# Causal masking of the row-maximum pass: from PE mask matmuls to a masked DVE reduction

A Trainium2 kernel in raw Bass, reviewed for correctness before it was run.

## The reference

~~~python
import numpy as np
import jax
import jax.numpy as jnp
def _softmax(x, axis=-1):
    return jax.nn.softmax(x, axis=axis)
def _gelu(x):
    return jax.nn.gelu(x, approximate=True)
def _silu(x):
    return jax.nn.silu(x)
def _sigmoid(x):
    return jax.nn.sigmoid(x)
def _layernorm(x, axis=-1, eps=1e-05):
    m = jnp.mean(x, axis=axis, keepdims=True)
    v = jnp.var(x, axis=axis, keepdims=True)
    return (x - m) / jnp.sqrt(v + eps)
def _scatter_add(tgt, idx, src, axis=0):
    return tgt.at[idx].add(src)
def _segment_sum(src, seg, n):
    return jax.ops.segment_sum(src, seg, n)
kernel_name = 'mk_recurrent_d1_jaxref_r4_e15d0d'
def setup_inputs(seed: int=0):
    np.random.seed(seed)
    _w = jnp.asarray
    def _L0_attn_setup():
        import jax, jax.numpy as jnp
        import numpy as np
        import math
        N_EMBD = 256
        N_HEAD = 16
        HEAD_DIM = N_EMBD // N_HEAD
        BLOCK_SIZE = 512
        ROPE_BASE = 10000.0
        B, T = (4, 512)
        def _rope_cache(n_pos):
            theta = 1.0 / ROPE_BASE ** (jnp.arange(0, HEAD_DIM, 2, dtype=jnp.float32) / HEAD_DIM)
            idx_theta = jnp.arange(n_pos, dtype=jnp.float32)[:, None] * theta[None, :]
            return (jnp.cos(idx_theta), jnp.sin(idx_theta))
        def _apply_rope(x):
            cos, sin = _rope_cache(x.shape[1])
            cos = cos[None, :, None, :]
            sin = sin[None, :, None, :]
            xs = x.reshape(*x.shape[:-1], HEAD_DIM // 2, 2)
            x0, x1 = (xs[..., 0], xs[..., 1])
            out = jnp.stack([x0 * cos - x1 * sin, x1 * cos + x0 * sin], axis=-1)
            return out.reshape(x.shape)
        key = jax.random.key(seed)
        ks = jax.random.split(key, 5)
        x = jax.random.normal(ks[0], (B, T, N_EMBD), dtype=jnp.float32)
        s1 = 1.0 / math.sqrt(N_EMBD)
        W_attn = jax.random.uniform(ks[1], (N_EMBD, 3 * N_EMBD), jnp.float32, -s1, s1)
        b_attn = jax.random.uniform(ks[2], (3 * N_EMBD,), jnp.float32, -s1, s1)
        W_proj = jax.random.uniform(ks[3], (N_EMBD, N_EMBD), jnp.float32, -s1, s1)
        b_proj = jax.random.uniform(ks[4], (N_EMBD,), jnp.float32, -s1, s1)
        return {'x': x, 'W_attn': W_attn, 'b_attn': b_attn, 'W_proj': W_proj, 'b_proj': b_proj}
    _L0_attn_in = _L0_attn_setup()
    def _L0_ffn_setup():
        import jax, jax.numpy as jnp
        import numpy as np
        DIM = 256
        HIDDEN = 768
        SCALE = 1.0 / 127.0
        def _dequant(w_int, dtype):
            return w_int.astype(dtype) * jnp.asarray(SCALE, dtype)
        key = jax.random.key(seed)
        k_x, k_g, k_u, k_d = jax.random.split(key, 4)
        x = jax.random.normal(k_x, (4, 512, DIM), dtype=jnp.float32)
        w_gate = jax.random.randint(k_g, (HIDDEN, DIM), -127, 128, dtype=jnp.int32)
        w_up = jax.random.randint(k_u, (HIDDEN, DIM), -127, 128, dtype=jnp.int32)
        w_down = jax.random.randint(k_d, (DIM, HIDDEN), -127, 128, dtype=jnp.int32)
        return {'x': x, 'w_gate': w_gate, 'w_up': w_up, 'w_down': w_down}
    _L0_ffn_in = _L0_ffn_setup()
    _d = {'L0_attn_x': _L0_attn_in['x'], 'L0_attn_W_attn': _L0_attn_in['W_attn'], 'L0_attn_b_attn': _L0_attn_in['b_attn'], 'L0_attn_W_proj': _L0_attn_in['W_proj'], 'L0_attn_b_proj': _L0_attn_in['b_proj'], 'L0_ffn_w_gate': _L0_ffn_in['w_gate'], 'L0_ffn_w_up': _L0_ffn_in['w_up'], 'L0_ffn_w_down': _L0_ffn_in['w_down']}
    _x0 = _d['L0_attn_x']
    _d['L0_attn_x'] = jax.random.normal(jax.random.fold_in(jax.random.key(seed), 1), (8, 1024, 256), dtype=_x0.dtype)
    del _x0
    return _d
def reference(L0_attn_x, L0_attn_W_attn, L0_attn_b_attn, L0_attn_W_proj, L0_attn_b_proj, L0_ffn_w_gate, L0_ffn_w_up, L0_ffn_w_down):
    def _L0_attn_ref(x, W_attn, b_attn, W_proj, b_proj):
        import jax, jax.numpy as jnp
        import numpy as np
        import math
        N_EMBD = 256
        N_HEAD = 16
        HEAD_DIM = N_EMBD // N_HEAD
        BLOCK_SIZE = 512
        ROPE_BASE = 10000.0
        B, T = (4, 512)
        def _rope_cache(n_pos):
            theta = 1.0 / ROPE_BASE ** (jnp.arange(0, HEAD_DIM, 2, dtype=jnp.float32) / HEAD_DIM)
            idx_theta = jnp.arange(n_pos, dtype=jnp.float32)[:, None] * theta[None, :]
            return (jnp.cos(idx_theta), jnp.sin(idx_theta))
        def _apply_rope(x):
            cos, sin = _rope_cache(x.shape[1])
            cos = cos[None, :, None, :]
            sin = sin[None, :, None, :]
            xs = x.reshape(*x.shape[:-1], HEAD_DIM // 2, 2)
            x0, x1 = (xs[..., 0], xs[..., 1])
            out = jnp.stack([x0 * cos - x1 * sin, x1 * cos + x0 * sin], axis=-1)
            return out.reshape(x.shape)
        Bx, Tx, C = x.shape
        qkv = jnp.einsum('btc,cd->btd', x, W_attn) + b_attn
        q, k, v = jnp.split(qkv, 3, axis=2)
        q = q.reshape(Bx, Tx, N_HEAD, HEAD_DIM).transpose(0, 2, 1, 3)
        k = k.reshape(Bx, Tx, N_HEAD, HEAD_DIM).transpose(0, 2, 1, 3)
        v = v.reshape(Bx, Tx, N_HEAD, HEAD_DIM).transpose(0, 2, 1, 3)
        q = _apply_rope(q)
        k = _apply_rope(k)
        scale = 1.0 / math.sqrt(HEAD_DIM)
        att = jnp.einsum('bhqd,bhkd->bhqk', q, k) * scale
        causal = jnp.tril(jnp.ones((Tx, Tx), dtype=bool))
        att = jnp.where(causal[None, None], att, -jnp.inf)
        att = jax.nn.softmax(att, axis=-1)
        y = jnp.einsum('bhqk,bhkd->bhqd', att, v)
        y = y.transpose(0, 2, 1, 3).reshape(Bx, Tx, C)
        return jnp.einsum('btc,cd->btd', y, W_proj) + b_proj
    def _L0_ffn_ref(x, w_gate, w_up, w_down):
        import jax, jax.numpy as jnp
        import numpy as np
        DIM = 256
        HIDDEN = 768
        SCALE = 1.0 / 127.0
        def _dequant(w_int, dtype):
            return w_int.astype(dtype) * jnp.asarray(SCALE, dtype)
        wg = _dequant(w_gate, x.dtype)
        wu = _dequant(w_up, x.dtype)
        wd = _dequant(w_down, x.dtype)
        gate = jnp.einsum('bsd,hd->bsh', x, wg)
        up = jnp.einsum('bsd,hd->bsh', x, wu)
        h = jax.nn.silu(gate) * up
        return jnp.einsum('bsh,dh->bsd', h, wd)
    x = L0_attn_x
    xn = _layernorm(x, axis=-1)
    s = _L0_attn_ref(xn, L0_attn_W_attn, L0_attn_b_attn, L0_attn_W_proj, L0_attn_b_proj)
    g = _silu(_L0_ffn_ref(xn, L0_ffn_w_gate, L0_ffn_w_up, L0_ffn_w_down))
    x = x + s * g
    return x
_drawn_inputs = setup_inputs
def setup_inputs(seed=0):
    import zlib
    import numpy as np
    out = dict(_drawn_inputs(seed))
    spreads = {}
    factors = {}
    for name, (base, spread) in spreads.items():
        noise = np.random.default_rng([zlib.crc32(name.encode()), seed]).standard_normal(out[name].shape)
        drawn = base * np.exp(spread * noise) if base else spread * noise
        out[name] = jnp.asarray(drawn.astype(out[name].dtype))
    for name, factor in factors.items():
        out[name] = (out[name] * factor).astype(out[name].dtype)
    return out
~~~

## The kernel before

This version passed the check below.

Parts that the change does not touch are left out, as marked.

~~~python
import numpy as np
import concourse.bass as bass
from concourse import mybir
from contextlib import ExitStack
B, T, C, H, D, HID = 8, 1024, 256, 16, 16, 768
P = 128
TT = T // P
GROUPS, GH = 4, 4
STEPS = 9
MIXED = 2
CH = 512
PARTS = 3
MROW = PARTS * D
TROW = MROW
MAXROW = TROW + TT
FAR = 65504.0
SIDE = 64
LEAD = 12
NST, NRING, NSET = 3, 4, 3
STACK_LOADS = 12
QK_BITS = 5
QK_SCALE = 4.0 ** QK_BITS
M_UNIT = 32768.0
QSCALE = 1.0 / 127.0
OUT_BITS = 4
OUT_UNIT = 2.0 ** OUT_BITS
EPS = 1e-5
NEG = -3.0e38
BLOCKS = [[(0, 0)], [(0, 1), (0, 3)], [(0, 2), (1, 6)], [(1, 4)], [(1, 5), (1, 7)], [(1, 0)], [(1, 1)], [(1, 2)], [(1, 3)]]
ITEMS = ('BF', 'EA', 'FF', 'FF', 'AE', 'AF', 'EA', 'EF', 'BF')
# ... lines 31 to 57 left out
SEGMENTS = item_segments()
TASKS = {
# ... lines 60 to 96 left out
SLOTS = GROUPS * STEPS
PRO_LN = [("LNS", p) for p in range(4)] + [("LNR",)] + [("LNA", tt) for tt in range(TT)]
FRONT = sorted([e for e, found in SEGMENTS.items() if all(t < 4 for t, _, _, _ in found)],
               key=lambda e: any(p for _, _, _, p in SEGMENTS[e]))
BACK = [e for e in SEGMENTS if e not in FRONT]
AHEAD = [(s, h) for s in range(STEPS, LEAD) for h in range(2)]
PRO_IN = [("TX", 0, 0), ("TX", 1, 0), ("TX", 0, 1), ("TX", 1, 1)]
PRO_QD = [("QD", 0, 0, 0), ("QD", 1, 0, 0)]
BESIDE = ([("QK", 0, which, c) for which in range(2) for c in range(2)]
# ... lines 106 to 114 left out
PRO_MX = ([("QD", 0, 1, 0)] + mx(FRONT[:1]) + [("QD", 1, 1, 0)] + mx(FRONT[1:2])
          + beside(mx(FRONT[2:]), [("QD", which, p, 1) for which in range(2) for p in range(2)], 1)
          + beside(mx(BACK + AHEAD[:1]), BESIDE, 2) + [("MT", 0)] + mx(AHEAD[1:]))
PRO = PRO_LN + PRO_IN + PRO_QD + PRO_MX
SUBS = [t for t in PRO if t[0] in ("QD", "QK")]
def maxima_at(kind, slot, half):
    return [("MX", slot, half)] if has_max(kind, slot) else []
EPI = [("YT", 3, 1), ("FT", 2), ("FT", 3), ("FP", 2), ("FP", 3)]
END_FROM = 16
END_TASKS = {
# ... lines 125 to 151 left out
LAG = {
# ... lines 153 to 157 left out
PART_OF = {"HI": "UPU", "LO": "UPU", "FP_G": "FP", "FP_X": "FP"}
# ... lines 159 to 180 left out
ORDER = {"pro": PRO, "epi": EPI}
# ... lines 182 to 204 left out
BANK = bank_uses()
HID_SCALE = 0.25 * OUT_UNIT * QSCALE ** 3
NEWTON = 3
SCALE_STEPS = 14
RSTD_STEPS = 2 + 4 * NEWTON
LN_EACH = 2 * TT + RSTD_STEPS
USES = [Tally(lambda k, t, b=b: [(t, name) for name in names_of(k, t) if BANK[k, t, name] == b])
        for b in range(NRING)]
BY = {name: Tally(lambda k, t, name=name: [t] if t[0] in name.split("+") else [])
# ... lines 214 to 246 left out
def build_program(nc, x, w_attn, b_attn, w_proj, b_proj, w_gate_t, w_up_t, w_down_t, rope_cos, rope_sin, out):
    fp32, bf16, fp16, i32 = mybir.dt.float32, mybir.dt.bfloat16, mybir.dt.float16, mybir.dt.int32
    ALU, ACT, AX = mybir.AluOpType, mybir.ActivationFunctionType, mybir.AxisListType
    parts_dram = nc.dram_tensor("parts_scratch", (2, 2, 2, P, T), fp16).ap()
    x_tiles = x.rearrange("b (t p) c -> b p t c", p=P)
    out_tiles = out.rearrange("b (t p) c -> b p t c", p=P)
    with ExitStack() as ctx:
        def sb(name, shape, dt):
            return ctx.enter_context(nc.sbuf_tensor(name, shape, dt))
        def sem(name):
            return ctx.enter_context(nc.semaphore(name))
# ... lines 258 to 268 left out
        b_dir = sb("b_dir", [P, 4], fp32)
        w_wide = sb("w_wide", [P, 2, 2, 2, 2, P], fp16)
        b_low = sb("b_low", [P, 4], fp32)
        pick = sb("pick", [P, 2, P], fp32)
        low_at = sb("low_at", [P, 2, 2 * D], fp32)
        low = sb("low", [P, 2], fp32)
        warm = sb("warm", [P, 1], fp32)
        b_qk = sb("b_qk", [P, 4], fp32)
        b_vc = sb("b_vc", [P, 2], fp32)
        b_pr = sb("b_pr", [P, C], fp32)
        ident = sb("ident", [P, P], fp32)
        ident16 = sb("ident16", [P, P], fp16)
        ident64 = sb("ident64", [P, 2, P], bf16)
        tri = sb("tri", [P, 2, P], bf16)
        parts = sb("parts", [P, 2, 2, T], fp16)
        xn = sb("xn", [P, TT, C], fp32)
        xh = sb("xh", [P, 2, T], fp16)
        xl = sb("xl", [P, 2, T], fp16)
        xh1 = sb("xh1", [P, 2, CH], fp16)
        xl1 = sb("xl1", [P, 2, CH], fp16)
        q_st = sb("q_st", [P, GROUPS, 2, T], fp16)
        k_st = sb("k_st", [P, GROUPS, 2, T], fp16)
        v_pad = sb("v_pad", [P, TT, H, D + 1], fp32)
        pexp = sb("pexp", [P, NSET * GH, CH], fp32)
        yT = sb("yT", [P, 2, CH], fp32)
        yn = sb("yn", [P, TT, C], fp32)
# ... lines 295 to 329 left out
        st = ctx.enter_context(nc.psum_tensor("st", [P, NST, CH], fp32))
        ring = ctx.enter_context(nc.psum_tensor("ring", [P, NRING, CH], fp32))
        acc = ctx.enter_context(nc.psum_tensor("acc", [P, CH], fp32))
# ... lines 333 to 366 left out
        qk_high = sem("qk_high")
        k_const = sem("k_const")
        scale_chain = sem("scale_chain")
        wmax_turned = sem("wmax_turned")
        nb_ready = sem("nb_ready")
        parts_out = [sem("q_parts_out"), sem("k_parts_out")]
        stack_in = [sem(f"stack_in{g}") for g in range(GROUPS)]
        mp_chain = sem("mp_chain")
        mrow_in = [sem(f"mrow_in{g}") for g in range(GROUPS)]
        st_ready = sem("st_ready")
        exp_done = sem("exp_done")
        tri_done = sem("tri_done")
        tri_in = sem("tri_in")
        pv_done = sem("pv_done")
        acc_out = sem("acc_out")
        yrec_ready = sem("yrec_ready")
        const0 = sem("const0")
        th_ready = sem("th_ready")
        h_full = sem("h_full")
        h_high = sem("h_high")
        h_low = sem("h_low")
        so_biased = sem("so_biased")
        so_scaled = sem("so_scaled")
        xo_in = [sem(f"xo_in{b}") for b in range(2)]
        o_ready = sem("o_ready")
# ... lines 392 to 395 left out
        block = ctx.enter_context(nc.Block())
        def turn(eng, we, wo, cos, sin, tmp, chain, base=0, scale=None):
            for dst, a, b in ((tmp[0], we, cos), (tmp[1], wo, sin), (tmp[2], wo, cos), (tmp[3], we, sin)):
                if scale is None:
# ... lines 400 to 402 left out
            last.then_inc(chain, 1)
            eng.wait_ge(chain, base + 1)
            eng.tensor_tensor(we, tmp[0], tmp[1], ALU.subtract)
            return eng.tensor_tensor(wo, tmp[2], tmp[3], ALU.add)
# ... lines 407 to 412 left out
        def rstd_steps(eng, kind, i, pause):
            base = LN_EACH * ln_number(kind, i) + 2 * TT
            def step(ins, k):
                ins.then_inc(ln_chain, 1)
                if k < 2 + 4 * NEWTON:
                    eng.wait_ge(ln_chain, base + k)
                    if pause is not None:
                        stand(eng, pause)
            eng.wait_ge(ln_chain, base)
            if pause is not None:
                stand(eng, pause)
# ... lines 424 to 426 left out
            for it in range(NEWTON):
# ... lines 428 to 431 left out
                step(eng.tensor_tensor(rstd[:, :], rstd[:, :], lnt[:, :], ALU.mult), k + 4)
        def bank(kind, task, name=""):
            return BANK[kind, task, name]
        def use(kind, i, task, name=""):
            return USES[bank(kind, task, name)].at(kind, i, (task, name))
        def wait_ready(eng, kind, i, task, name=""):
            eng.wait_ge(ring_ready[bank(kind, task, name)], use(kind, i, task, name))
        def wait_done(eng, kind, i, task, name=""):
            eng.wait_ge(ring_free[bank(kind, task, name)], use(kind, i, task, name))
        def load_stack(eng, pause, i, g, which, stores):
            stack = (q_st, k_st)[which]
# ... lines 443 to 447 left out
            for a in range(2):
                for r, part in enumerate((0, 0, 1) if which == 0 else (0, 1, 0)):
                    eng.dma_start(stack[SIDE * a + D * r:SIDE * a + D * r + D, g, :, :], parted[a, part])\
                        .then_inc(stack_in[g], 16)
        def rows_of_maxima(eng, g, heads):
            for jj in heads:
                row = SIDE * (jj // 2) + MAXROW
# ... lines 455 to 469 left out
        def _(sp):
# ... lines 471 to 530 left out
            def prologue():
# ... lines 532 to 535 left out
                sp.dma_start(cos_four[:, :], rope_cos[0:1, :].rearrange("o (t n) -> (o t) n", n=SIDE))\
                    .then_inc(w_in["rope_four"], 16)
                sp.dma_start(sin_four[:, :], rope_sin[0:1, :].rearrange("o (t n) -> (o t) n", n=SIDE))\
                    .then_inc(w_in["rope_four"], 16)
                sp.dma_start(cosb, rope_cos.rearrange("p (a n) -> p a n", a=2)).then_inc(w_in["rope"], 16)
                sp.dma_start(sinb, rope_sin.rearrange("p (a n) -> p a n", a=2)).then_inc(w_in["rope"], 16)
                sp.dma_start(w_pr[:, :, :], w_proj.rearrange("(k p) n -> p k n", p=P)).then_inc(w_in["proj"], 16)
                sp.dma_start(b_pr[:, :], b_proj.broadcast_to([P, C])).then_inc(w_in["rest"], 16)
                sp.dma_start(b_vc[:, :], b_attn[:, 2 * C:3 * C].rearrange("o (k p) -> p (o k)", p=P),
                             allow_slow_non_contiguous=True).then_inc(w_in["bias_v"], 16)
                sp.wait_ge(k_const, 5)
                lasting_rows(1, GROUPS, kr_in)
                sp.wait_ge(const_ready, 7)
                sp.dma_start(tri[64:P, :, :], tri[0:64, :, :]).then_inc(tri_in, 16)
                sp.dma_start(w_raw["gate"], w_gate_t.rearrange("(k p) n -> p k n", p=P)).then_inc(w_in["gate"], 16)
                sp.dma_start(w_raw["up"], w_up_t.rearrange("(k p) n -> p k n", p=P)).then_inc(w_in["up"], 16)
                sp.dma_start(w_raw["down"], w_down_t.rearrange("(k p) n -> p k n", p=P)).then_inc(w_in["down"], 16)
                sp.wait_ge(sub_done, SUBS.index(("QD", 1, 1, 1)) + 1)
                stand(sp, sp_stand)
                lasting_rows(0, 1, kc_in)
                store_parts("pro", 0, 0, 0)
                store_parts("pro", 0, 0, 1)
                load_stacks(0, 1, 1)
                store_parts("pro", 0, 1, 0)
                store_parts("pro", 0, 1, 1)
                wait_done(sp, "pro", 0, ("MT", 0))
# ... lines 562 to 588 left out
        def _(pe):
# ... lines 590 to 593 left out
            def scores(i, g, n, p):
# ... lines 595 to 598 left out
                for qc, kb, at in placed(n):
                    w = width(qc, kb)
                    q0 = (qc + 1) * CH - w
                    for a in range(2):
                        index = GH * (STEPS * (4 * i + g) + n) + 2 * p + a
                        if at == 0:
                            wait(pe, exp_done, index - NST + 1)
                        rows = slice(SIDE * a, SIDE * a + MAXROW + 2)
                        mm = nc.tensor.matmul(st[:, (GH * n + 2 * p + a) % NST, at:at + w],
                                              k_st[rows, g, p, kb * P:(kb + 1) * P],
                                              q_st[rows, g, p, q0:q0 + w], start=True, stop=True)
                        if at + w == CH:
                            mm.then_inc(st_ready, 1)
            def maxima(kind, i, slot, half):
                _, g, s = max_of(kind, i, slot)
                t_ring = ("MX", slot, half)
                found = SEGMENTS[s, half]
                diag = [k0 + w == (t + 1) * P for t, k0, w, _ in found]
                if (s, half) == (0, 0) and (kind, g) != ("pro", 0):
                    batch_of = 0 if kind == "pro" else i + (slot + LEAD) // SLOTS
                    pe.wait_ge(stack_in[g], 16 * STACK_LOADS * (batch_of + (g > 0)))
                whole = (kind, g) == ("pro", 0)
                if (kind, s, half) == ("pro", 0, 0) and g == 1:
                    pe.wait_ge(kr_in, 64)
                at = 0
                for k, (t, k0, w, p) in enumerate(found):
                    for a in range(2):
                        if k == 0:
                            dst, ready = take(kind, i, t_ring, a)
                        else:
                            b = bank(kind, t_ring, a)
                            dst, ready = ring[:, b, :], ring_ready[b]
                        rows = slice(SIDE * a, SIDE * a + (MROW if whole else MAXROW))
                        mm = nc.tensor.matmul(dst[:, at:at + w], q_st[rows, g, p, t * P:(t + 1) * P],
                                              k_st[rows, g, p, k0:k0 + w], start=k == 0, stop=not diag[0])
                        if not diag[0]:
                            mm.then_inc(ready, 1)
                    at += w
                if diag[0]:
                    n = len(found)
                    pitch = found[-1][2]
                    for h in range(2):
                        keys = P if whole and h == 0 else 64
                        first = pitch - P + 64 * h
                        for a in range(2):
                            b = bank(kind, t_ring, a)
                            rows = slice(SIDE * a, SIDE * a + 64)
                            tail = ring[:, b, CH - n * pitch:CH].rearrange("p (s w) -> p s w", s=n)[:, :, first:first + keys]
                            mm = nc.tensor.matmul(tail, ident64[rows, h, :], tri[rows, 0:n, 0:keys], start=False, stop=h == 1)
                            if h == 1:
                                mm.then_inc(ring_ready[b], 1)
            def values(i, g, n):
                unit = 4 * i + g
                if diagonals(n):
                    pe.wait_ge(tri_done, diag_count(unit, n))
                else:
                    pe.wait_ge(exp_done, GH * (STEPS * unit + n + 1))
                if n in (0, MIXED + 1):
                    wait(pe, acc_out, 2 * unit + (n > 0))
                found = value_blocks(n)
                for k, (m, block_) in enumerate(found):
                    qc, kb, at = placed(m)[block_]
                    w = width(qc, kb)
                    for j in range(GH):
                        mm = nc.tensor.matmul(acc[32 * j:32 * j + D + 1, CH - w:CH], v_pad[:, kb, GH * g + j, :],
                                              pexp[:, GH * (m % NSET) + j, at:at + w],
                                              start=k == 0 and n in (0, MIXED + 1),
                                              stop=k == len(found) - 1 and n in (MIXED, STEPS - 1))
                mm.then_inc(pv_done, 1)
            def products(dst, pairs):
                for k, (left, right) in enumerate(pairs):
                    mm = nc.tensor.matmul(dst, left, right, start=k == 0, stop=k == len(pairs) - 1)
                return mm
            def task(kind, i, t):
                if t[0] == "TX":
# ... lines 674 to 676 left out
                    for tt in range(4):
                        mm = nc.tensor.transpose(dst[:, tt * P:(tt + 1) * P],
                                                 xn[:, 4 * c + tt, kt * P:(kt + 1) * P], ident[:, :])
                    mm.then_inc(ready, 1)
                if t[0] == "QK":
                    _, hf_, which, c = t
# ... lines 683 to 701 left out
                if t[0] == "V":
# ... lines 703 to 705 left out
                    for tt in range(4):
                        toks = slice((4 * tq + tt) * P, (4 * tq + tt + 1) * P)
                        mm = products(dst[:, tt * P:(tt + 1) * P],
                                      [pair for kt in range(2)
                                       for pair in ((xh[:, kt, toks], w16[:, 0, kt, cols]),
                                                    (xh[:, kt, toks], w16[:, 1, kt, cols]),
                                                    (xl[:, kt, toks], w16[:, 0, kt, cols]))])
                    mm.then_inc(ready, 1)
                if t[0] in ("UPG", "UPU"):
                    _, c, m = t
# ... lines 716 to 729 left out
                if t[0] == "YT":
# ... lines 731 to 734 left out
                    for tt in range(4):
                        mm = nc.tensor.transpose(dst[:, tt * P:(tt + 1) * P], yT[:, qc, tt * P:(tt + 1) * P],
                                                 ident[:, :])
                    mm.then_inc(ready, 1)
                if t[0] == "FT":
                    tp = t[1]
# ... lines 741 to 747 left out
                    for kt in range(2):
                        for t2 in range(2):
                            mm = nc.tensor.transpose(dst[:, kt * 2 * P + t2 * P:kt * 2 * P + (t2 + 1) * P],
                                                     yn[:, 2 * tp + t2, kt * P:(kt + 1) * P], ident[:, :])
                    mm.then_inc(ready, 1)
                if t[0] == "FP":
                    tp = t[1]
                    wait_done(pe, kind, i, ("FT",) + t[1:])
                    dst, ready = take(kind, i, t)
                    for t2 in range(2):
                        toks = slice(t2 * P, (t2 + 1) * P)
                        mm = products(dst[:, t2 * C:(t2 + 1) * C],
                                      [pair for kt in range(2)
                                       for pair in ((ynT[:, tp % 2, 0, kt, toks], w_pr16[:, 0, kt, :]),
                                                    (ynT[:, tp % 2, 0, kt, toks], w_pr16[:, 1, kt, :]),
                                                    (ynT[:, tp % 2, 1, kt, toks], w_pr16[:, 0, kt, :]))])
                    mm.then_inc(ready, 1)
                if t[0] == "MT":
                    pe.wait_ge(mp_chain, 3 * BY["MT"].at(kind, i, t))
                    dst, ready = take(kind, i, t)
                    for tt in range(TT):
                        mm = nc.tensor.transpose(dst[0:2 * GH, :].bitcast(fp16)[:, tt * P:(tt + 1) * P],
                                                 mx_p[:, tt, :, :].rearrange("p j a -> p (j a)"), ident16[:, :])
                    mm.then_inc(ready, 1)
                if t[0] == "BP":
                    pe.wait_ge(bv_ready, 1)
                    pe.wait_ge(w_in["proj"], 16)
                    dst, ready = take(kind, i, t)
                    for kt in range(2):
                        mm = nc.tensor.matmul(dst[:, 0:C], bv_wide[:, kt, :], w_pr[:, kt, :], start=kt == 0, stop=kt == 1)
                    mm.then_inc(ready, 1)
            def prologue():
                pe.wait_ge(const_ready, 1)
                pe.wait_ge(scale_chain, 3)
                nc.tensor.transpose(st[0:4, 0, 0:P], w_top[:, :], ident[:, :]).then_inc(wmax_turned, 1)
                pe.wait_ge(scale_chain, 6)
                pe.wait_ge(ones_ready, 1)
                nc.tensor.matmul(st[:, 1, 0:4], ones4[:, :], diag4[:, :], start=True, stop=True)\
                    .then_inc(wmax_turned, 1)
                pe.wait_ge(b_turned, 1)
                nc.tensor.transpose(st[:, 2, 0:4], b_four[:, :], ident[0:4, 0:4]).then_inc(b_spread, 1)
                pe.wait_ge(pick_ready, 2)
                pe.wait_ge(b_dir_chain, 1)
                for p in range(2):
                    mm = nc.tensor.matmul(st[:, 1, 8 + 2 * p:10 + 2 * p], pick[:, p, :],
                                          b_qk[:, :].rearrange("p (w h) -> p w h", h=2)[:, :, 0], start=True, stop=True)
                mm.then_inc(b_spread, 1)
                for t in PRO_IN:
                    task("pro", 0, t)
                for t in PRO_QD:
                    pe.wait_ge(wide_high, 2 * t[1] + 2)
                    pe.wait_ge(wide_low, 2 * t[1] + 2)
                    task("pro", 0, t)
                pe.wait_ge(const_ready, 7)
                pe.wait_ge(tri_in, 16)
                for t in PRO_MX:
                    if t == ("MX",) + FRONT[0]:
                        pe.wait_ge(sub_done, SUBS.index(("QD", 1, 0, 0)) + 1)
                    if t == ("MX",) + FRONT[2]:
                        pe.wait_ge(sub_done, SUBS.index(("QD", 1, 1, 0)) + 1)
                    if t == ("MX",) + BACK[0]:
                        pe.wait_ge(sub_done, SUBS.index(("QD", 1, 1, 1)) + 1)
                    if t == ("V", 0, 0):
                        pe.wait_ge(w_high, 3)
                        pe.wait_ge(w_low, 3)
                    if t[0] == "MX":
                        maxima("pro", 0, t[1], t[2])
# ... lines 815 to 839 left out
        def _(act):
            def exps(i, g, n, p):
# ... lines 842 to 844 left out
                for j in (2 * p, 2 * p + 1):
                    act.wait_ge(st_ready, GH * step + j + 1)
                    nc.scalar.activation(pexp[:, GH * (n % NSET) + j, :], st[:, (GH * n + j) % NST, :], ACT.Exp,
                                         scale=1.0 / (QK_SCALE * np.sqrt(D))).then_inc(exp_done, 1)
            def copy_acc(i, g, qc):
                act.wait_ge(pv_done, STEPS * (4 * i + g) + (MIXED + 1 if qc == 0 else STEPS))
# ... lines 851 to 855 left out
            def task(kind, i, t):
# ... lines 857 to 859 left out
                if t[0] == "TX":
                    _, kt, c = t
                    if kind != "pro" and c == 1:
                        act.wait_ge(xc_done, 2 * (i + 1))
                    nc.scalar.activation(xh[:, kt, c * CH:(c + 1) * CH], src, ACT.Copy).then_inc(xh_ready, 1)
                if t[0] == "QD":
                    _, which, p, c = t
# ... lines 867 to 872 left out
                if t[0] == "QK":
# ... lines 874 to 879 left out
                    if kind == "pro":
                        k = SUBS.index(t)
                        wait(act, sub_done, k - 1)
                        nc.scalar.activation(full_of[k % 2], src, ACT.Identity, bias=bias).then_inc(ring_free[b], 1)
                if t[0] == "V":
                    _, hf_, tq = t
# ... lines 886 to 892 left out
                if t[0] == "UPU":
                    wait(act, h_full, BY["UPU"].at(kind, i, t) - 2)
                    nc.scalar.activation(ups[:, t[2] % 2, :], src, ACT.Copy, scale=HID_SCALE).then_inc(ring_free[b], 1)
                if t[0] == "DN":
                    wait_th(kind, i, t)
# ... lines 898 to 911 left out
            def prologue():
# ... lines 913 to 932 left out
                nc.scalar.activation(w16[:, 0, :, 2 * C:3 * C], w_qkv[:, :, 2 * C:3 * C], ACT.Identity,
                                     scale=unit[:, 2:3]).then_inc(w_high, 1)
                for t in parts_of("scalar", PRO_QD + PRO_MX):
                    if t == ("QD",) + PRO_QD[0][1:]:
# ... lines 937 to 945 left out
                rows_of_maxima(act, 0, (2, 3))
                act.wait_ge(sub_done, len(SUBS))
            def body(kind, i):
                for slot in range(SLOTS):
# ... lines 950 to 959 left out
                copy_acc(B - 1, GROUPS - 1, 1)
                for t in parts_of("scalar", EPI):
                    if t[0] != "FP":
                        task("epi", B, t)
            run(act, body, prologue, epilogue)
        @block.vector
        def _(dve):
            def max_take(kind, i, slot, half):
                _, g, s = max_of(kind, i, slot)
                t_ring = ("MX", slot, half)
                par = g % 2
                found = SEGMENTS[s, half]
                if found[0][0] == found[-1][0]:
                    t, k0, w, _ = found[0]
                    parts_of_bank = [(t, k0, w, [p for _, _, _, p in found])]
                else:
                    parts_of_bank = [(t, k0, w, [p]) for t, k0, w, p in found]
                for a in range(2):
                    b = bank(kind, t_ring, a)
                    wait_ready(dve, kind, i, t_ring, a)
                    at = 0
                    for t, k0, w, heads in parts_of_bank:
                        hs = slice(heads[0], heads[-1] + 1)
                        dst = mx_b[:, par, a, hs, t - 4:t - 3] if k0 else mx_a[:, par, a, hs, t:t + 1]
                        src = ring[:, b, at:at + len(heads) * w].rearrange("p (s w) -> p s w", w=w)
                        top_ = nc.vector.reduce_max(dst, src, AX.X)
                        at += len(heads) * w
                    top_.then_inc(ring_free[b], 1)
            def split_maxima(kind, i, t):
                par = t[1] % 2
                base = 3 * (BY["MT"].at(kind, i, t) - 1)
                m = mx_a[:, par, :, :, :]
                m_t = m.rearrange("p a j t -> p t (a j)")
                wait_done(dve, *last_max(kind, i, t), 1)
                nc.vector.tensor_tensor(m[:, :, :, 4:8], m[:, :, :, 4:8], mx_b[:, par, :, :, :], ALU.max)\
                    .then_inc(mp_chain, 1)
                dve.wait_ge(mp_chain, base + 1)
                if kind != "pro":
                    wait_ready(dve, *mt_before(kind, i, t))
                nc.vector.tensor_scalar(mx_p[:, :, :, 0], m_t, -1.0 / M_UNIT, None, ALU.mult).then_inc(mp_chain, 1)
                dve.wait_ge(mp_chain, base + 2)
                nc.vector.scalar_tensor_tensor(out=mx_p[:, :, :, 1], in0=m_t, scalar=-1.0 / M_UNIT,
                                               in1=mx_p[:, :, :, 0], op0=ALU.mult,
# ... lines 1003 to 1014 left out
            def task(kind, i, t):
# ... lines 1016 to 1033 left out
                if t[0] == "UPG":
                    dve.wait_ge(th_ready, BY["UPG+DN"].at(kind, i, t))
                    wait(dve, h_full, BY["UPG"].at(kind, i, t) - 2)
                    nc.vector.scalar_tensor_tensor(out=ga[:, t[2] % 2, :], in0=th[:, th_buffer(kind, t), :], scalar=1.0,
                                                   in1=src, op0=ALU.add, op1=ALU.mult).then_inc(ring_free[b], 1)
                if t[0] == "DN":
                    c, tt = t[1:3]
# ... lines 1041 to 1063 left out
                if t[0] == "BP":
                    dve.wait_ge(w_in["rest"], 16)
                    wait_ready(dve, kind, i, t)
                    nc.vector.tensor_tensor(b_pr[:, :], b_pr[:, :], src[:, 0:C], ALU.add).then_inc(bp_chain, 1)
                    dve.wait_ge(bp_chain, 1)
                    nc.vector.tensor_scalar(b_pr[:, :], b_pr[:, :], 1.0 / OUT_UNIT, None, ALU.mult)\
                        .then_inc(ring_free[b], 1)
            def weight_maxima():
                dve.wait_ge(w_in["attn"], 16)
                nc.vector.tensor_reduce(w_top[:, 0:3], w_qkv.rearrange("p k (a n) -> p a k n", a=3), AX.XY,
                                        ALU.max, apply_absolute_value=True).then_inc(scale_chain, 1)
            def scale_step(ins, count):
                ins.then_inc(scale_chain, 1)
                dve.wait_ge(scale_chain, count)
            def spread_maxima():
                dve.wait_ge(wmax_turned, 1)
                scale_step(nc.vector.tensor_reduce(top4[:, :], st[0:4, 0, 0:P], AX.X, ALU.max), 4)
                scale_step(nc.vector.scalar_tensor_tensor(out=top4[0:2, :], in0=b_top[:, :], scalar=1.0 / np.sqrt(C),
                                                          in1=top4[0:2, :], op0=ALU.mult, op1=ALU.max), 5)
                dve.wait_ge(const_ready, 1)
                scale_step(nc.vector.tensor_scalar(diag4[:, :], ident[0:4, 0:4], top4[:, :], None, ALU.mult), 6)
            def scales():
# ... lines 1086 to 1103 left out
            def rstd_first():
                base = LN_EACH - RSTD_STEPS
                def step(ins, k, count=1):
                    ins.then_inc(ln_chain, count)
                    dve.wait_ge(ln_chain, base + k + count - 1)
                dve.wait_ge(ln_chain, base)
                step(nc.vector.tensor_scalar(lne[:, :], lnv[:, :, 1], EPS, None, ALU.add), 1)
# ... lines 1111 to 1203 left out
            def finish(t):
# ... lines 1205 to 1221 left out
                o = xo[:, tp % 2, :, :].rearrange("p t c -> p (t c)")
                nc.vector.tensor_tensor(o, o, s, ALU.add).then_inc(o_last, 1)
            def epilogue():
                for t in parts_of("vector", EPI):
# ... lines 1226 to 1231 left out
        def _(pool):
            def mask(i, g, n):
                pool.wait_ge(exp_done, GH * (STEPS * (4 * i + g) + n + 1))
                stand(pool, pool_stand)
                for at in diagonals(n):
                    t = pexp[:, GH * (n % NSET):GH * (n % NSET) + GH, at:at + P]
                    nc.gpsimd.affine_select(out=t, in_=t, compare_op=ALU.is_ge, fill=0.0, base=0,
                                            pattern=[[0, GH], [1, P]], channel_multiplier=-1).then_inc(tri_done, 1)
            def task(kind, i, t):
                if t[0] == "LNR":
# ... lines 1242 to 1246 left out
                if t[0] == "XC":
# ... lines 1248 to 1252 left out
                    dst, src = ((xh1, xh), (xl1, xl))[t[1]]
                    nc.gpsimd.tensor_copy(dst[:, :, :], src[:, :, CH:T]).then_inc(xc_done, 1)
                if t[0] == "UPU":
                    _, c, m = t
# ... lines 1257 to 1271 left out
                if t[0] in ("FP", "FP_G", "FP_X"):
# ... lines 1273 to 1276 left out
                    if t[0] == "FP":
                        wait_done(pool, kind, i, whole)
                        s2 = s.rearrange("p (t c) -> p t c", t=2)
                        nc.gpsimd.tensor_tensor(s2, s2, b_pr[:, :].rearrange("p (o c) -> p o c", o=1)
                                                .broadcast_to([P, 2, C]), ALU.add).then_inc(so_biased, 1)
                    if t[0] == "FP_G":
                        if tp == 3:
# ... lines 1284 to 1287 left out
                    if t[0] == "FP_X":
                        pool.wait_ge(so_scaled, k)
                        pool.wait_ge(xo_in[tp % 2], 16 * (2 * own_batch(i, t) + tp // 2 + 1))
                        o = xo[:, tp % 2, :, :].rearrange("p t c -> p (t c)")
                        nc.gpsimd.tensor_tensor(o, o, s, ALU.add).then_inc(o_ready, 1)
            def prologue():
                pool.memset(warm[:, :], 0.0).then_inc(warm_ready, 1)
                pool.memset(ident[:, :], 0.0).then_inc(const0, 1)
                pool.memset(ones4[:, :], 1.0).then_inc(ones_ready, 1)
                pool.wait_ge(const0, 1)
                pool.affine_select(out=ident[:, :], in_=ident[:, :], compare_op=ALU.not_equal, fill=1.0, base=0,
                                   pattern=[[-1, P]], channel_multiplier=1).then_inc(const_ready, 1)
                pool.memset(low_at[:, :, :], 0.0).then_inc(const0, 1)
                pool.memset(pick[:, :, :], 0.0).then_inc(const0, 1)
                pool.memset(ident16[:, :], 0.0).then_inc(const0, 1)
                pool.memset(ident64[:, :, :], 0.0).then_inc(const0, 1)
                pool.memset(tri[:, :, :], 0.0).then_inc(const0, 1)
                pool.memset(hf[0:64, 0, :], 0.0).then_inc(k_const, 1)
                pool.memset(hf[0:64, 1, :], float(np.uint32(0x78007800).view(np.float32))).then_inc(k_const, 1)
                pool.wait_ge(const0, 6)
                for p in range(2):
                    m = pick[:, p, :].rearrange("p (a r d) -> p a r d", a=2, d=D)
                    pool.affine_select(out=m, in_=m, compare_op=ALU.not_equal, fill=1.0, base=-2 * D * p,
                                       pattern=[[-D, 2], [0, 4], [-1, D]], channel_multiplier=1).then_inc(pick_ready, 1)
                for which, part in ((0, 2), (1, 1)):
                    m = low_at[:, which, :].rearrange("p (a d) -> p a d", d=D)
                    pool.affine_select(out=m, in_=m, compare_op=ALU.not_equal, fill=1.0, base=-D * part,
                                       pattern=[[-SIDE, 2], [-1, D]], channel_multiplier=1).then_inc(pick_ready, 1)
                pool.affine_select(out=ident16[:, :], in_=ident16[:, :], compare_op=ALU.not_equal, fill=1.0, base=0,
                                   pattern=[[-1, P]], channel_multiplier=1).then_inc(const_ready, 1)
                pool.wait_ge(k_const, 2)
                pool.affine_select(out=k_rows[0:64, :], in_=k_rows[0:64, :], compare_op=ALU.is_ge, fill=0.0, base=-MAXROW,
                                   pattern=[[0, T]], channel_multiplier=1).then_inc(k_const, 1)
                for source, half, far in ((q_rows, 0, -FAR), (k_rows, 1, FAR)):
                    m = source[0:64, :].rearrange("r (t h n) -> r t h n", t=TT, h=2)[:, :, half, :]
                    if half == 1:
                        pool.wait_ge(k_const, 4)
                    pool.affine_select(out=m, in_=m, compare_op=ALU.not_equal, fill=far, base=-TROW,
                                       pattern=[[-1, TT], [0, 64]], channel_multiplier=1).then_inc(k_const, 1)
                pool.wait_ge(w_in["bias"], 16)
                pool.wait_ge(w_in["rope_four"], 32)
                bv = b_four[:, :].rearrange("p (n two) -> p n two", two=2)
                turn(pool, bv[:, :, 0], bv[:, :, 1], cos_four[:, :], sin_four[:, :],
                     [b_tmp[:, k, :] for k in range(4)], b_chain).then_inc(b_turned, 1)
                for h in range(2):
                    e = ident64[:, h, 64 * h:64 * h + 64]
                    for side in range(2):
                        pool.affine_select(out=e, in_=e, compare_op=ALU.not_equal, fill=1.0, base=-64 * side,
                                           pattern=[[-1, 64]], channel_multiplier=1).then_inc(const_ready, 1)
                        if side == 0:
                            pool.wait_ge(const_ready, 2 * h + 3)
                pool.affine_select(out=tri[:, :, :], in_=tri[:, :, :], compare_op=ALU.is_ge, fill=NEG,
                                   base=0, pattern=[[0, 2], [-1, P]], channel_multiplier=1).then_inc(const_ready, 1)
                pool.memset(v_pad[:, :, 0:8, D:D + 1], 1.0).then_inc(ones_ready, 1)
                pool.memset(v_pad[:, :, 8:16, D:D + 1], 1.0).then_inc(ones_ready, 1)
                pool.wait_ge(ones_ready, 3)
                for which in range(2):
                    pool.wait_ge(w_low, which + 1)
                    for kt in range(2):
                        dst, four = wide(1, which, kt, w16[:, 1, kt, which * C:which * C + SIDE])
                        nc.gpsimd.tensor_copy(dst, four).then_inc(wide_low, 1)
                def sub(t):
                    k = SUBS.index(t)
                    wait_done(pool, "pro", 0, t)
                    if t[0] == "QD":
# ... lines 1353 to 1385 left out
_OUT = ((B, T, C), "float32")
def kernel(**inputs):
# ... lines 1388 to 1392 left out
    tables = {n: np.ascontiguousarray(np.broadcast_to(np.tile(f(angle).astype(np.float32).reshape(1, -1), (1, 2)),
# ... lines 1394 to 1408 left out
    for name, a in arrays.items():
        a = np.ascontiguousarray(a)
        maps[f"in_{name}"] = a
        args.append(nc.dram_tensor(f"in_{name}", a.shape, _mybir.dt.from_np(a.dtype), kind="ExternalInput").ap())
    shape, dtype = _OUT
    out = nc.dram_tensor("out_0", shape, _mybir.dt.from_np(np.dtype(dtype)), kind="ExternalOutput").ap()
# ... lines 1415 to 1418 left out
~~~

## The change

The pass that finds each query's largest score used to add the causal mask on the tensor engine, with extra matmuls of `ident64` and a bf16 `tri` accumulated into the score bank. The new version drops those matmuls. The vector engine adds an fp32 mask row and takes the maximum in one `tensor_tensor_reduce`, whose elementwise output goes to the unused buffer `masked`. The constants, their semaphores and the DMA that copied half of `tri` are simplified to match, which frees tensor-engine time and shortens the prologue.

~~~diff
--- before.py
+++ after.py
@@ -277,10 +277,10 @@
         b_vc = sb("b_vc", [P, 2], fp32)
         b_pr = sb("b_pr", [P, C], fp32)
         ident = sb("ident", [P, P], fp32)
         ident16 = sb("ident16", [P, P], fp16)
-        ident64 = sb("ident64", [P, 2, P], bf16)
-        tri = sb("tri", [P, 2, P], bf16)
+        tri = sb("tri", [P, CH], fp32)
+        masked = sb("masked", [P, CH], bf16)
         parts = sb("parts", [P, 2, 2, T], fp16)
         xn = sb("xn", [P, TT, C], fp32)
         xh = sb("xh", [P, 2, T], fp16)
         xl = sb("xl", [P, 2, T], fp16)
@@ -375,9 +375,9 @@
         mrow_in = [sem(f"mrow_in{g}") for g in range(GROUPS)]
         st_ready = sem("st_ready")
         exp_done = sem("exp_done")
         tri_done = sem("tri_done")
-        tri_in = sem("tri_in")
+        tri_ready = sem("tri_ready")
         pv_done = sem("pv_done")
         acc_out = sem("acc_out")
         yrec_ready = sem("yrec_ready")
         const0 = sem("const0")
@@ -544,10 +544,8 @@
                 sp.dma_start(b_vc[:, :], b_attn[:, 2 * C:3 * C].rearrange("o (k p) -> p (o k)", p=P),
                              allow_slow_non_contiguous=True).then_inc(w_in["bias_v"], 16)
                 sp.wait_ge(k_const, 5)
                 lasting_rows(1, GROUPS, kr_in)
-                sp.wait_ge(const_ready, 7)
-                sp.dma_start(tri[64:P, :, :], tri[0:64, :, :]).then_inc(tri_in, 16)
                 sp.dma_start(w_raw["gate"], w_gate_t.rearrange("(k p) n -> p k n", p=P)).then_inc(w_in["gate"], 16)
                 sp.dma_start(w_raw["up"], w_up_t.rearrange("(k p) n -> p k n", p=P)).then_inc(w_in["up"], 16)
                 sp.dma_start(w_raw["down"], w_down_t.rearrange("(k p) n -> p k n", p=P)).then_inc(w_in["down"], 16)
                 sp.wait_ge(sub_done, SUBS.index(("QD", 1, 1, 1)) + 1)
@@ -612,9 +610,8 @@
             def maxima(kind, i, slot, half):
                 _, g, s = max_of(kind, i, slot)
                 t_ring = ("MX", slot, half)
                 found = SEGMENTS[s, half]
-                diag = [k0 + w == (t + 1) * P for t, k0, w, _ in found]
                 if (s, half) == (0, 0) and (kind, g) != ("pro", 0):
                     batch_of = 0 if kind == "pro" else i + (slot + LEAD) // SLOTS
                     pe.wait_ge(stack_in[g], 16 * STACK_LOADS * (batch_of + (g > 0)))
                 whole = (kind, g) == ("pro", 0)
@@ -629,25 +626,12 @@
                             b = bank(kind, t_ring, a)
                             dst, ready = ring[:, b, :], ring_ready[b]
                         rows = slice(SIDE * a, SIDE * a + (MROW if whole else MAXROW))
                         mm = nc.tensor.matmul(dst[:, at:at + w], q_st[rows, g, p, t * P:(t + 1) * P],
-                                              k_st[rows, g, p, k0:k0 + w], start=k == 0, stop=not diag[0])
-                        if not diag[0]:
+                                              k_st[rows, g, p, k0:k0 + w], start=k == 0, stop=True)
+                        if k == len(found) - 1:
                             mm.then_inc(ready, 1)
                     at += w
-                if diag[0]:
-                    n = len(found)
-                    pitch = found[-1][2]
-                    for h in range(2):
-                        keys = P if whole and h == 0 else 64
-                        first = pitch - P + 64 * h
-                        for a in range(2):
-                            b = bank(kind, t_ring, a)
-                            rows = slice(SIDE * a, SIDE * a + 64)
-                            tail = ring[:, b, CH - n * pitch:CH].rearrange("p (s w) -> p s w", s=n)[:, :, first:first + keys]
-                            mm = nc.tensor.matmul(tail, ident64[rows, h, :], tri[rows, 0:n, 0:keys], start=False, stop=h == 1)
-                            if h == 1:
-                                mm.then_inc(ring_ready[b], 1)
             def values(i, g, n):
                 unit = 4 * i + g
                 if diagonals(n):
                     pe.wait_ge(tri_done, diag_count(unit, n))
@@ -797,10 +781,8 @@
                 for t in PRO_QD:
                     pe.wait_ge(wide_high, 2 * t[1] + 2)
                     pe.wait_ge(wide_low, 2 * t[1] + 2)
                     task("pro", 0, t)
-                pe.wait_ge(const_ready, 7)
-                pe.wait_ge(tri_in, 16)
                 for t in PRO_MX:
                     if t == ("MX",) + FRONT[0]:
                         pe.wait_ge(sub_done, SUBS.index(("QD", 1, 0, 0)) + 1)
                     if t == ("MX",) + FRONT[2]:
@@ -968,23 +950,24 @@
                 _, g, s = max_of(kind, i, slot)
                 t_ring = ("MX", slot, half)
                 par = g % 2
                 found = SEGMENTS[s, half]
-                if found[0][0] == found[-1][0]:
-                    t, k0, w, _ = found[0]
-                    parts_of_bank = [(t, k0, w, [p for _, _, _, p in found])]
-                else:
-                    parts_of_bank = [(t, k0, w, [p]) for t, k0, w, p in found]
+                if (kind, t_ring) == ("pro", ("MX",) + FRONT[0]):
+                    dve.wait_ge(tri_ready, 1)
                 for a in range(2):
                     b = bank(kind, t_ring, a)
                     wait_ready(dve, kind, i, t_ring, a)
                     at = 0
-                    for t, k0, w, heads in parts_of_bank:
-                        hs = slice(heads[0], heads[-1] + 1)
-                        dst = mx_b[:, par, a, hs, t - 4:t - 3] if k0 else mx_a[:, par, a, hs, t:t + 1]
-                        src = ring[:, b, at:at + len(heads) * w].rearrange("p (s w) -> p s w", w=w)
-                        top_ = nc.vector.reduce_max(dst, src, AX.X)
-                        at += len(heads) * w
+                    for t, k0, w, p in found:
+                        dst = mx_b[:, par, a, p, t - 4:t - 3] if k0 else mx_a[:, par, a, p, t:t + 1]
+                        src = ring[:, b, at:at + w]
+                        if k0 + w == (t + 1) * P:
+                            top_ = nc.vector.tensor_tensor_reduce(
+                                out=masked[:, CH - w:CH], in0=src, in1=tri[:, CH - w:CH], scale=1.0, scalar=NEG,
+                                op0=ALU.add, op1=ALU.max, accum_out=dst)
+                        else:
+                            top_ = nc.vector.reduce_max(dst, src, AX.X)
+                        at += w
                     top_.then_inc(ring_free[b], 1)
             def split_maxima(kind, i, t):
                 par = t[1] % 2
                 base = 3 * (BY["MT"].at(kind, i, t) - 1)
@@ -1299,13 +1282,12 @@
                                    pattern=[[-1, P]], channel_multiplier=1).then_inc(const_ready, 1)
                 pool.memset(low_at[:, :, :], 0.0).then_inc(const0, 1)
                 pool.memset(pick[:, :, :], 0.0).then_inc(const0, 1)
                 pool.memset(ident16[:, :], 0.0).then_inc(const0, 1)
-                pool.memset(ident64[:, :, :], 0.0).then_inc(const0, 1)
-                pool.memset(tri[:, :, :], 0.0).then_inc(const0, 1)
+                pool.memset(tri[:, :], 0.0).then_inc(const0, 1)
                 pool.memset(hf[0:64, 0, :], 0.0).then_inc(k_const, 1)
                 pool.memset(hf[0:64, 1, :], float(np.uint32(0x78007800).view(np.float32))).then_inc(k_const, 1)
-                pool.wait_ge(const0, 6)
+                pool.wait_ge(const0, 5)
                 for p in range(2):
                     m = pick[:, p, :].rearrange("p (a r d) -> p a r d", a=2, d=D)
                     pool.affine_select(out=m, in_=m, compare_op=ALU.not_equal, fill=1.0, base=-2 * D * p,
                                        pattern=[[-D, 2], [0, 4], [-1, D]], channel_multiplier=1).then_inc(pick_ready, 1)
@@ -1328,17 +1310,10 @@
                 pool.wait_ge(w_in["rope_four"], 32)
                 bv = b_four[:, :].rearrange("p (n two) -> p n two", two=2)
                 turn(pool, bv[:, :, 0], bv[:, :, 1], cos_four[:, :], sin_four[:, :],
                      [b_tmp[:, k, :] for k in range(4)], b_chain).then_inc(b_turned, 1)
-                for h in range(2):
-                    e = ident64[:, h, 64 * h:64 * h + 64]
-                    for side in range(2):
-                        pool.affine_select(out=e, in_=e, compare_op=ALU.not_equal, fill=1.0, base=-64 * side,
-                                           pattern=[[-1, 64]], channel_multiplier=1).then_inc(const_ready, 1)
-                        if side == 0:
-                            pool.wait_ge(const_ready, 2 * h + 3)
-                pool.affine_select(out=tri[:, :, :], in_=tri[:, :, :], compare_op=ALU.is_ge, fill=NEG,
-                                   base=0, pattern=[[0, 2], [-1, P]], channel_multiplier=1).then_inc(const_ready, 1)
+                pool.affine_select(out=tri[:, CH - P:CH], in_=tri[:, CH - P:CH], compare_op=ALU.is_ge, fill=NEG,
+                                   base=0, pattern=[[-1, P]], channel_multiplier=1).then_inc(tri_ready, 1)
                 pool.memset(v_pad[:, :, 0:8, D:D + 1], 1.0).then_inc(ones_ready, 1)
                 pool.memset(v_pad[:, :, 8:16, D:D + 1], 1.0).then_inc(ones_ready, 1)
                 pool.wait_ge(ones_ready, 3)
                 for which in range(2):
~~~

## The check

The check is the build for the chip, then a run in the instruction-level simulator with its race detector on. The run must end, and the outputs must be finite and agree with the reference within bounds. The ways it can end:

A. it passes
B. a data race: two accesses to the same memory (SBUF, PSUM or DRAM) that nothing orders, a PSUM bank conflict among them
C. a semaphore race: a wait that different increments can meet, or an increment or clear that is not ordered with a wait and can change what the wait sees
D. deadlock or hang: instructions wait on each other for ever, whether the build finds the cycle, the simulator stops, or the run times out
E. NaN or inf turns up in an output or on the way
F. wrong values: finite, but they differ from the reference by more than the check allows
G. a read of memory that was never written or still holds another tile's data, or an access out of bounds
H. the build refuses the kernel: no space, an operand or instruction that the hardware rules do not allow, or a check of the builder such as low-precision accumulation
I. the chip stops the program with an error

## The review, before the run

**Score banks and `ring_ready`.** A bank holds one or two segments that fill 512 columns. Before, a diagonal bank was signalled once, by the `h == 1` mask matmul; a full 512-wide bank was signalled by its single matmul. Now `if k == len(found) - 1: mm.then_inc(ready, 1)` gives one increment per bank and use, so the `USES` counts still hold. The second segment runs with `start=False` on columns the first did not write. The first matmul's `start=True` cleared the bits of the whole bank, so the second overwrites, as it did before. `stop=True` on both is new; the Trainium skill's PSUM page says the last-matmul flag has no effect on the bits.

**Bank release.** `top_.then_inc(ring_free[b], 1)` sits on the last reduction of each bank, one per bank. `split_maxima` still waits on it before reading `mx_a` and `mx_b`.

**Mask geometry.** Output partitions are queries and columns are keys. The `affine_select` on `tri[:, CH - P:CH]` keeps 0 where partition − column ≥ 0 and fills `NEG` elsewhere. The slice `tri[:, CH - w:CH]` puts that block over the last 128 keys, which is the diagonal when `k0 + w == (t + 1) * P`. For w = 128, 256, 384 and 512 the slices start at 384, 256, 128 and 0, all inside the memset area.

**Numerics.** `-FAR * FAR` is about −4.3e9 and vanishes beside −3e38, so the sum does not overflow. bf16 also holds −3e38. Each row keeps its diagonal key, so the maximum is a real score. It only shifts the softmax, so even a bf16-rounded maximum would be harmless.

**Constants.** `const0` now counts `ident`, `low_at`, `pick`, `ident16` and `tri`: five, matching `pool.wait_ge(const0, 5)`. `const_ready` now stops at 2. The two shown waits for 7 are removed, and the shown ones left ask for 1.

**`ident16`.** The PE's wait for 7 also covered its read in `MT`. It is still ordered. `pe.wait_ge(b_turned, 1)` follows a later Pool instruction, and `turn` already relies on one engine's increment covering earlier instructions: only the last of its four products increments. The path `tri_ready` to DVE to `mp_chain` gives the same order.

**`tri` and deadlock.** Pool writes it, and the DVE waits `tri_ready` before its first `MX` task, `FRONT[0]`. Pool reaches that write after only DMA waits and its own chains, so no cycle appears. Without the tri wait, SP starts the `w_raw` loads earlier. Those loads are no longer ordered after Pool's bias rotation. Only an alias of a small Pool buffer would matter, and none is visible.

**`masked`, the place deserving least trust.** Consecutive reductions write overlapping columns with no semaphore between them. With segments of 384 and 128, the writes are `masked[:, 128:512]` and then `masked[:, 384:512]`. Nothing reads the buffer, so the only hazard is write-after-write on one in-order engine. Most of the visible same-engine waits in this kernel guard a read after a write. The Trainium skill's VectorE page measures the stale case as a read after a write too. A detector that also demands a wait between same-engine writes would report this; that is the main route to failure.

**Operands.** One PSUM input and one SBUF input is legal. Both start at partition 0, shapes are [P, w], and `accum_out` is [P, 1]. The accumulation is a max, so a low-precision-sum check should not apply. It remains unproved that the builder takes add and max with a bf16 output here and treats `scalar` as the initial value.

**Space.** `ident64` and the old `tri` took 1024 bytes per partition; the new `tri` and `masked` take 3072. The extra 2 KiB must fit in a pool whose full list is not visible.

Chances: A 66%, B 15%, C 1%, D 3%, E 1%, F 4%, G 1%, H 8%, I 1%.

Forecast: A.

## The result

The version failed with a data race.

~~~text
RaceCondition: Single-core race (core 0)
WRITE(masked) without proper synchronization with prior op WRITE(masked) which is DVE instruction #70, but this WRITE is only synchronized with DVE instructions through #67.
Prior Instruction I-17508 : DVE TENSOR_TENSOR_REDUCE_ADD_MAX wait:S[ring_ready3]>=2 out=[dt.bfloat16@masked_set:[[512, 128], [1, 512]], dt.float32@mx_a_set+3:[[64, 128], [1, 1]]] in=[dt.float32@ring_set+1536:[[2048, 128], [1, 512]], dt.float32@tri_set:[[512, 128], [1, 512]], -300000000000000000000000000000000000000, 1] isa_opcode=174 verify=True op_name=TENSOR_TENSOR_REDUCE_ADD_MAX rd1_en=True subdim=0 shape=CustomDveShape.TTSS imm2=0.0 row=2 perf_max=0 stateful=False 
Current Instruction I-17510 : DVE TENSOR_TENSOR_REDUCE_ADD_MAX wait:S[ring_ready0]>=3 out=[dt.bfloat16@masked_set:[[512, 128], [1, 512]], dt.float32@mx_a_set+19:[[64, 128], [1, 1]]] in=[dt.float32@ring_set:[[2048, 128], [1, 512]], dt.float32@tri_set:[[512, 128], [1, 512]], -300000000000000000000000000000000000000, 1] isa_opcode=174 verify=True op_name=TENSOR_TENSOR_REDUCE_ADD_MAX rd1_en=True subdim=0 shape=CustomDveShape.TTSS imm2=0.0 row=2 perf_max=0 stateful=False 
~~~

## The repair

A later version passed the same check. Against the failing version:

~~~diff
--- before.py
+++ after.py
@@ -273,19 +273,18 @@
         low_at = sb("low_at", [P, 2, 2 * D], fp32)
         low = sb("low", [P, 2], fp32)
         warm = sb("warm", [P, 1], fp32)
         b_qk = sb("b_qk", [P, 4], fp32)
         b_vc = sb("b_vc", [P, 2], fp32)
         b_pr = sb("b_pr", [P, C], fp32)
         ident = sb("ident", [P, P], fp32)
         ident16 = sb("ident16", [P, P], fp16)
         tri = sb("tri", [P, CH], fp32)
-        masked = sb("masked", [P, CH], bf16)
         parts = sb("parts", [P, 2, 2, T], fp16)
         xn = sb("xn", [P, TT, C], fp32)
         xh = sb("xh", [P, 2, T], fp16)
         xl = sb("xl", [P, 2, T], fp16)
         xh1 = sb("xh1", [P, 2, CH], fp16)
         xl1 = sb("xl1", [P, 2, CH], fp16)
         q_st = sb("q_st", [P, GROUPS, 2, T], fp16)
         k_st = sb("k_st", [P, GROUPS, 2, T], fp16)
         v_pad = sb("v_pad", [P, TT, H, D + 1], fp32)
@@ -621,19 +620,20 @@
                 for k, (t, k0, w, p) in enumerate(found):
                     for a in range(2):
                         if k == 0:
                             dst, ready = take(kind, i, t_ring, a)
                         else:
                             b = bank(kind, t_ring, a)
                             dst, ready = ring[:, b, :], ring_ready[b]
                         rows = slice(SIDE * a, SIDE * a + (MROW if whole else MAXROW))
                         mm = nc.tensor.matmul(dst[:, at:at + w], q_st[rows, g, p, t * P:(t + 1) * P],
-                                              k_st[rows, g, p, k0:k0 + w], start=k == 0, stop=True)
+                                              k_st[rows, g, p, k0:k0 + w], start=k == 0,
+                                              stop=k == len(found) - 1)
                         if k == len(found) - 1:
                             mm.then_inc(ready, 1)
                     at += w
             def values(i, g, n):
                 unit = 4 * i + g
                 if diagonals(n):
                     pe.wait_ge(tri_done, diag_count(unit, n))
                 else:
                     pe.wait_ge(exp_done, GH * (STEPS * unit + n + 1))
@@ -956,19 +956,19 @@
                 for a in range(2):
                     b = bank(kind, t_ring, a)
                     wait_ready(dve, kind, i, t_ring, a)
                     at = 0
                     for t, k0, w, p in found:
                         dst = mx_b[:, par, a, p, t - 4:t - 3] if k0 else mx_a[:, par, a, p, t:t + 1]
                         src = ring[:, b, at:at + w]
                         if k0 + w == (t + 1) * P:
                             top_ = nc.vector.tensor_tensor_reduce(
-                                out=masked[:, CH - w:CH], in0=src, in1=tri[:, CH - w:CH], scale=1.0, scalar=NEG,
+                                out=src, in0=src, in1=tri[:, CH - w:CH], scale=1.0, scalar=NEG,
                                 op0=ALU.add, op1=ALU.max, accum_out=dst)
                         else:
                             top_ = nc.vector.reduce_max(dst, src, AX.X)
                         at += w
                     top_.then_inc(ring_free[b], 1)
             def split_maxima(kind, i, t):
                 par = t[1] % 2
                 base = 3 * (BY["MT"].at(kind, i, t) - 1)
                 m = mx_a[:, par, :, :, :]
~~~

## Which parts matter

Each of these was run through the same check:

- only the part of the repair at lines 630 to 630 (from `k_st[rows, g, p, k0:k0 + w], start=k == 0, stop=True)`) of the failing version: failed with a data race, as before
- the repair without its part at lines 282 to 282 (from `masked = sb("masked", [P, CH], bf16)`) of the failing version: passed the check

## Why

The fault is the shared scratch output of the new reduction in `max_take`:

`out=masked[:, CH - w:CH], in0=src, in1=tri[:, CH - w:CH], scale=1.0, scalar=NEG,`

`masked` is one buffer of 512 columns. Every diagonal reduction writes its last `w` columns, so any two of them overlap at least in columns 384 to 511. The old code had no such buffer, since `reduce_max` wrote only its own entries of `mx_a` or `mx_b`.

The message names the two sides of one task. The reported row of `mx_a` is 64 floats, which fits two parities, two sides, two heads and eight tiles. Offset 3 is then parity 0, side `a` = 0, head 0, `t` = 3. Offset 19 is 16 + 3, the same entry for `a` = 1. The width of 512 agrees, because `k0 + w == (t + 1) * P` gives 0 + 512 = 4 * 128. Both instructions therefore write all of `masked`.

Between the two, the loop over `a` has only `wait_ready(dve, kind, i, t_ring, a)`. The tool shows it as `wait:S[ring_ready0]>=3` on the second instruction. The PE raises that semaphore when the bank-0 matmul is done. That matmul has no reason to wait for the bank-3 reduction. The helper `take` is left out, but releases are counted bank by bank, so the wait to expect there is for an earlier release of the matmul's own bank, and what the PE can then hand on to the DVE is older DVE work.

That fits "only synchronized with DVE instructions through #67" when the prior write is #70. The first reduction carries at most the increment of `ring_free[3]`, and the DVE waits for no such increment before its next write. The detector does not take program order on the DVE as ordering these two writes.

The line of the repair that removes the race is `out=src, in0=src, in1=tri[:, CH - w:CH], scale=1.0, scalar=NEG,`. The elementwise result now goes back into the score columns it came from. The two sides use different banks, and two segments of one bank use disjoint columns, so no two reductions share bytes before the bank is released. The next user of the bank comes after `top_.then_inc(ring_free[b], 1)`, and the users of the ring shown in full overwrite it, with a transpose or with a first matmul that has `start=True`, so the masked values left behind do no harm there. `src` is fp32, so the write into PSUM is 4 bytes wide. This cures the conflict as the checker defines it, because the shared location is gone.

Removing `masked = sb("masked", [P, CH], bf16)` is tidying. The repair without that part passed.

The `stop=k == len(found) - 1` change alone failed with a data race as before, so it is not the cure. Whether `out=src` passes without it is not run.

Other cures are possible: a DVE semaphore waited on before each write of `masked`, or several scratch buffers with a wait before reuse. Both are not run. The evidence also does not show which instruction #67 is, nor whether other pairs on `masked` would have been reported after this one.

## On a chip

Wrong results from this race are not to be expected on a chip, so in effect only the checker objects. By the diff, `masked` is only ever written, so the order in which the two writes land cannot reach `mx_a`, `mx_b` or the output. The same-engine hazard that the Trainium skill's VectorE page measures is a read after a write, and no run on a chip is shown.

## The review in hindsight

The review named the cause and chose another letter. It called `masked` the place deserving least trust, saw that "consecutive reductions write overlapping columns with no semaphore between them", and wrote that a detector demanding a wait between same-engine writes would report it. It then gave B 15%.

The sentence "the only hazard is write-after-write on one in-order engine" is true. What went wrong is the weight drawn from it: the forecast treated it as likely that the race detector accepts program order for two such writes. The support offered was that most of the visible same-engine waits guard reads after writes. That shows what earlier code needed, not what the checker excuses. The PE's accumulating matmuls, as in `products`, do write the same PSUM bytes with no wait between them, but no DVE line shown in the old kernel has two unordered writes to overlapping bytes, so it gave no precedent for the DVE. The measured stale read on silicon answers a question about harm on the chip, not about the check.

The code was enough to see that nothing shown orders the two writes. `CH - w:CH` always includes the last 128 columns, the loop runs `a` = 0 and then `a` = 1, and the only wait between the two writes is on a PE semaphore that the first reduction does not feed. The arithmetic of the example of 384 and 128 columns was sound, but the plainer pair was the two sides of one task.

The runs bear on some of the rest: changing the `stop` flag alone left the race in place, the builder accepted the bf16 output with add and max, and the repair that keeps `masked` beside the new `tri` shows that both fit.

## What to carry to other kernels

When a fused instruction needs an output that nobody wants, that dump buffer is still written memory to the race detector. Two writes of it by the DVE need an ordering wait or an explicit drain between them, or disjoint bytes, to satisfy this detector, even if nothing reads it. When a change replaces an instruction by one with an additional output, list that output's writers over consecutive trips and find the semaphore between each pair. Writing back into an operand that already has a ready and free protocol can give the output an ordering without a new semaphore, as it did here; check first that nothing later needs the operand's old values and, in PSUM, that the written elements are 4 bytes wide.
